# A change to a kernel

A Trainium2 kernel in raw Bass. Each change is traced through the code before it is run; then its result is given, and at the end why.

## The inputs

From the reference program:

~~~python
kernel_name = 'mk_macaron_d1_jaxref_r4_0d79b4'
~~~

The reference program's inputs, by name, type and shape:

~~~text
L0_attn_x: float32 [8, 512, 256]
L0_attn_Wk: float32 [64, 256]
L0_attn_bk: float32 [64]
L0_attn_Wv: float32 [256, 256]
L0_attn_bv: float32 [256]
L0_attn_Wq: float32 [64, 256]
L0_attn_bq: float32 [64]
L0_attn_gamma: float32 [256]
L0_attn_beta: float32 [256]
L0_ffn_wqkv: float32 [2, 256, 1536]
L0_ffn_q_scale: float32 [2, 64]
L0_ffn_k_scale: float32 [2, 64]
L0_ffn_wo: float32 [2, 512, 256]
L0_ffn_ln_g: float32 [2, 256]
L0_ffn_ln_b: float32 [2, 256]
L0_ffn_w1: float32 [2, 256, 1364]
L0_ffn_b1: float32 [2, 1364]
L0_ffn_w2: float32 [2, 682, 256]
L0_ffn_b2: float32 [2, 256]
~~~

## The kernel

This version passes the check below. Parts that the changes do not touch are left out, as marked.

~~~python
import numpy as np
import concourse.bass as bass
from concourse import mybir
from contextlib import ExitStack
F32 = mybir.dt.float32
F32R = mybir.dt.float32r
BF16 = mybir.dt.bfloat16
ALU = mybir.AluOpType
ACT = mybir.ActivationFunctionType
AX = mybir.AxisListType
P = 128
B, N, D = 8, 512, 256
DEPTH, HEADS, DH = 2, 8, 64
INNER = HEADS * DH
WINDOW = 128
HID = int(D * 4 * 2 / 3)
DS = 64
NT = N // P
KT = D // P
PAIRS = HEADS // 2
MT = -(-HID // P)
# ... lines 22 to 24 left out
TTT_LR = 0.01
LN_EPS = 1e-5
LAYERS = 2 * DEPTH
PT_BANK = (4, 5, 3, 4)
# ... lines 29 to 34 stand in the diff
        def sb(name, shape, dt=F32):
            return ctx.enter_context(nc.sbuf_tensor(name, shape, dt))
        credits = {}
        def sem(name, credit=1):
            made = ctx.enter_context(nc.semaphore(name))
            credits[id(made)] = (made, credit)
            return made
        def at(which, count):
            value = count + credits[id(which)][1]
            return max(value, 1) if isinstance(value, int) else value
        HL = 2
        def under(name, words):
            with nc.sbuf_tensor(name, [P, words], F32) as made:
                return made
        Y = sb("Y", [P, B * NT, D])
# ... lines 50 to 56 stand in the diff
        b1 = sb("b1", [P, DEPTH, 2, MT])
# ... lines 58 to 62 left out
        m_hT = under("mid_hT", HL * KT * (N + 1))
        hT = sb("hT", [P, HL, KT * (N + 1)], F32R)
        sq = sb("sq", [P, 2, INNER])
        ssk = sb("ssk", [P, HEADS])
        ssq = sb("ssq", [P, HEADS])
        ssg = sb("ssg", [P, 2, HEADS])
# ... lines 69 to 78 stand in the diff
        nb = sb("nb", [P, HEADS])
# ... lines 80 to 83 left out
        m_oT = under("mid_oT", HL * PAIRS * P)
        oT = sb("oT", [P, HL, PAIRS, P], F32R)
        h2 = sb("h2", [P, NT, D])
        m_h2T = under("mid_h2T", HL * KT * (N + 1))
        h2T = sb("h2T", [P, HL, KT * (N + 1)], F32R)
# ... lines 89 to 91 left out
        rs = sb("rs", [P, 2, 5])
# ... lines 93 to 104 stand in the diff
        s_const = sem("constants_ready", 0)
# ... lines 106 to 118 left out
        w1_loaded, w2_loaded = sem("w1_loaded", 0), sem("w2_loaded", 0)
        qrot, krot = sem("qrot"), sem("krot")
        qt_ps, kt_ps = sem("qt_ps"), sem("kt_ps")
        qt_hi, qt_lo, kt_hi, kt_lo, v_sb = sem("qt_hi"), sem("qt_lo"), sem("kt_hi"), sem("kt_lo"), sem("v_sb")
# ... lines 123 to 137 left out
        h2t_hi, h2t_lo = sem("h2t_hi"), sem("h2t_lo")
# ... lines 139 to 144 stand in the diff
        DP = D // 2
        def columns(buf, part, lo, n):
            return buf[:, part, :].rearrange("p (k c) -> p k c", k=KT)[:, :, lo:lo + n]
        def shifted(buf, part, k, lo, n):
            return buf[:, part, k * N + lo:k * N + lo + n]
        def place(hd):
            return 4 * (hd // 4) + 2 * (hd % 2) + hd // 2 % 2
        def idx(L, b, t):
            return 4 * b + (32 * L + t)
# ... lines 154 to 161 left out
        def flat(ap, lo, n):
            names = "abcde"[:len(ap.shape) - 1]
            return ap.rearrange("p " + " ".join(names) + " -> p (" + " ".join(names) + ")")[:, lo:lo + n]
        def cut(ap, n):
            return ap.rearrange("p (a c) -> p a c", a=n)
        x_in = A["x"].rearrange("b (t p) d -> p b t d", p=P)
        x_out = A["out"].rearrange("b (t p) d -> p b t d", p=P)
        xw_loaded = [sem("xw0_loaded", 0), sem("xw1_loaded", 0)]
        xo_loaded, xo_mixed, xo_stored = sem("x_out_loaded", 0), sem("x_out_mixed"), sem("x_out_stored", 0)
        pair = range(2)
# ... lines 172 to 205 stand in the diff
            return ap.unsqueeze(1).to_broadcast([P, n, ap.shape[-1]])
        def msem(name):
            return sem("mid_" + name, 0)
        def msems(name):
            return [msem(f"{name}{i}") for i in pair]
        T_W = msem("constants")
        t_stored = [msems(f"x_stored{par}_") for par in range(2)]
        t_loaded = [msems(f"x_loaded{par}_") for par in range(2)]
        t_x, t_st, t_mv, t_va, t_rs, t_xz = (msem(k) for k in ("x", "stats", "moments", "var", "rstd", "x_and_z"))
        f_st, f_mv, f_va, f_rs = (msem("out_" + k) for k in ("stats", "moments", "var", "rstd"))
        t_h, t_zt_ps, t_zt = (msems(k) for k in ("h", "zT_ps", "zT"))
# ... lines 217 to 228 stand in the diff
        PIECES = (("wqkv", 1), ("wqkv", 0), ("wqkv", 2), ("wo", 0), ("w1", 0), ("w1", 1), ("w1", 2))
        W1_COLS = ((0, 512), (512, 1024), (1024, W1W))
        def piece_cols(name, j):
            return W1_COLS[j] if name == "w1" else (j * INNER, (j + 1) * INNER)
# ... lines 233 to 246 stand in the diff
            if name == "wo":
                return wo[:, part, :, :]
            lo, hi = piece_cols(name, j)
            return (wqkv if name == "wqkv" else w1)[:, :, part, lo:hi]
        raw_loaded = [sem(f"raw{i}_loaded", 0) for i in range(len(PIECES))]
        wp_hi, wp_lo = sem("piece_hi", 0), sem("piece_lo", 0)
# ... lines 253 to 261 left out
        def width(i):
            name, j, k = NEXT[i]
            lo, hi = piece_cols(name, j)
# ... lines 265 to 281 left out
        def _(e):
# ... lines 283 to 293 left out
            def load_wqkv(L):
# ... lines 295 to 297 left out
                for c, used in ((1, k_ps), (0, q_ps), (2, v_ps)):
                    e.wait_ge(used, at(used, 32 * L))
                    for k in range(KT):
                        e.dma_start(wqkv[:, k, :, c * INNER:(c + 1) * INNER].bitcast(F32), view[:, k, :, c, :]).then_inc(wqkv_loaded[c], 16)
                e.wait_ge(rotq, at(rotq, 32 * L))
                e.dma_start(rot[:, :, :, :].rearrange("p t f d -> p (t f d)"), rot_s[L % 2]).then_inc(rot_loaded, 16)
            def load_rest(L):
                dd = L % 2
                e.wait_ge(nx_stored, at(nx_stored, 16 * len(NEXT)))
                stats_moved(L - 1, B - 1)
                e.wait_ge(wo_ps, at(wo_ps, 32 * L))
# ... lines 309 to 319 stand in the diff
                name, j = PIECES[i]
                src = A[name][0].rearrange("(k p) n -> p k n", p=P)
                if name != "wo":
                    lo, hi = piece_cols(name, j)
                    src = src[:, :, lo:hi]
# ... lines 325 to 329 left out
            def load_next(i):
# ... lines 331 to 334 left out
                else:
                    lo, hi = piece_cols(name, j)
                    e.dma_start(next_part(i, 1), A[name][1, k * P:(k + 1) * P, lo:hi]).then_inc(nx_loaded, 16)
            def store_next(i):
# ... lines 339 to 342 left out
                else:
                    lo, hi = piece_cols(name, j)
# ... lines 345 to 354 left out
            def load_out(b):
                if b == 0:
                    for i in pair:
                        for par in range(2):
# ... lines 359 to 365 stand in the diff
            def load_mid(p, i):
                e.dma_start(x_mid[p % 2][i], x_in[:, 2 * p + i, :, :]).then_inc(t_loaded[p % 2][i], 16)
            def mid_entry(L, b):
                stats_moved(L, b)
                e.wait_ge(kt_ps, at(kt_ps, idx(L, b, NT - 1) + 1))
                e.wait_ge(qt_ps, at(qt_ps, idx(L, b, NT - 1) + 1))
# ... lines 372 to 388 left out
            def sequence(L, b, last=False):
# ... lines 390 to 396 left out
                if last and L + 1 < LAYERS:
                    load_wqkv(L + 1)
                move_stats(L, b, 2, st_moved[1])
# ... lines 400 to 406 stand in the diff
                    load_next(i)
                if L == LAYERS - 1 and last:
                    load_out(b)
                move_stats(L, b, 3, st_moved[1])
                if L % 2 and b == 0:
                    stats_moved(L, b)
                    load_w2(L)
# ... lines 414 to 425 stand in the diff
                    load_rest(L + 1)
                if L == LAYERS - 1 and b:
# ... lines 428 to 433 left out
            load_x(0)
# ... lines 435 to 440 stand in the diff
            mid_stage()
# ... lines 442 to 447 left out
        def _(e):
# ... lines 449 to 473 left out
            def XB(L, b, t):
                n, dd = idx(L, b, t), L % 2
                e.wait_ge(xa_done, at(xa_done, n + 1))
                e.wait_ge(xf_done, at(xf_done, n - 1))
                e.tensor_tensor(xb[:, t % 2, :], xt(Y, b, t), b2[:, dd, :], ALU.add).then_inc(xb_done, 1)
# ... lines 479 to 482 left out
            def LN(L, b, half):
# ... lines 484 to 489 stand in the diff
                    if prev:
                        XB(*prev, t)
# ... lines 492 to 494 left out
                        A1(*ahead, (L, b, 0) if t == 2 else None)
# ... lines 496 to 504 stand in the diff
                    e.wait_ge(late_const, at(late_const, LATE_CONST))
                for L in range(DEPTH * ps, DEPTH * ps + DEPTH):
                    first, last = L == DEPTH * ps, L == DEPTH * ps + DEPTH - 1
                    sequence(L, 0, None if first else (L - 1, B - 1), (L, 1))
                    for b in range(1, B - 1):
# ... lines 510 to 524 left out
            def out_rstd(p, i):
                k = 2 * p + i
                e.wait_ge(f_va, at(f_va, k + 1))
                if p:
                    e.wait_ge(s_ln, at(s_ln, 32 + 4 * (k - 1)))
                e.tensor_tensor(rs0[:, i, :], va0[:, i, :], small[:, 0:1].to_broadcast([P, NT]), ALU.pow).then_inc(f_rs, 1)
                e.wait_ge(f_rs, at(f_rs, 2 * k + 1))
                e.tensor_tensor(off2[:, i, :], rs0[:, i, :], neg2[:, i, :], ALU.mult).then_inc(f_rs, 1)
# ... lines 533 to 562 left out
            for p in range(B // 2):
# ... lines 564 to 569 stand in the diff
            def A0(L, b, t):
# ... lines 571 to 573 left out
                e.activation(columns(hT, 0, t * P, P), cut(bank[2][:, 0:D], KT), ACT.Copy).then_inc(ht_hi, 1)
            def A1(L, b, t):
# ... lines 576 to 581 left out
                e.activation(sq[:, 1, :], bank[1][:, :], ACT.Square).then_inc(sqq, 1)
                e.wait_ge(v_ps, at(v_ps, m + 1))
                e.wait_ge(pv_ps, at(pv_ps, m - 2))
                e.activation(v[:, t, :], bank[2][:, :], ACT.Copy).then_inc(v_sb, 1)
            def A2(L, b, t):
                m = idx(L, b, t)
                e.wait_ge(kt_ps, at(kt_ps, m + 1))
# ... lines 589 to 595 stand in the diff
                e.wait_ge(nb_done, at(nb_done, 4 * n + j + 1))
# ... lines 597 to 643 left out
            def G(L, b, half, i):
                job, mt = 6 * half + i, JOBS[i]
                if L < DEPTH and b == 0 and job == 0:
                    e.wait_ge(b1_step, at(b1_step, (2, 8)[L]))
                    e.wait_ge(wp_lo, at(wp_lo, len(PIECES)))
                e.wait_ge(w1_ps, at(w1_ps, 12 * b + (96 * L + job + 1)))
                e.wait_ge(u_done, at(u_done, 12 * b + (96 * L + job - 1)))
                if mt < MT - 1:
                    e.activation(gg[:, job % 2, :], bank[job % 4][:, 256:512], ACT.Gelu,
                                 bias=b1[:, L % 2, 1, mt:mt + 1]).then_inc(gelu_done, 1)
# ... lines 654 to 659 stand in the diff
                    ahead2 = (L, b, t + 2) if t < NT - 2 else nxt and (*nxt, t - 2)
# ... lines 661 to 676 left out
                e.wait_ge(st_done, at(st_done, idx(L, b, 3) + 1))
# ... lines 678 to 687 stand in the diff
                    if L == DEPTH and b == 1 and mt < NT:
# ... lines 689 to 694 stand in the diff
                    split_hi(1)
# ... lines 696 to 737 left out
            def mid_pair(p):
# ... lines 739 to 741 left out
                for f in range(2):
                    e.wait_ge(t_kq_ps, at(t_kq_ps, 2 * p + f + 1))
                    e.activation(kqT[:, f, :], bank[KQ_BANK[f]][:, :], ACT.Identity, bias=tv[:, 2 * KT + f:2 * KT + f + 1]).then_inc(t_kq, 1)
                e.wait_ge(t_kn_ps, at(t_kn_ps, p + 1))
                for i in pair:
                    m = e.activation(vk[i][:, :, D:D + DS], bank[KQ_BANK[0]][:, :].rearrange("p (c i d) -> p i c d", c=NT, i=2)[:, i, :, :], ACT.Copy)
                m.then_inc(t_kn, 1)
                for i in pair:
# ... lines 750 to 756 stand in the diff
                        e.wait_ge(t_p_ps[i], at(t_p_ps[i], (LV + 1) * p + l + 1))
                        e.activation(mx[i][rows, :, :].rearrange("p c k -> p (c k)"), bank[LP_BANK[i]][rows, 0:256], ACT.Copy).then_inc(t_p[i], 1)
                    if more and l in (3, 4):
                        mid_zT(p + 1, l - 3)
                for i in pair:
                    e.wait_ge(t_i_ps[i], at(t_i_ps[i], TI * p + TI))
                    e.activation(wholeT[i][0:64, :, 64:P], cut(bank[LUT_BANK[i]][0:64, 0:256], NT), ACT.Copy, scale=-1.0).then_inc(t_q[i], 1)
# ... lines 764 to 805 left out
        def _(e):
# ... lines 807 to 834 left out
            def A2(L, b, t, i):
                m = idx(L, b, t)
                src, added, done = ((kr, krot, kt_ps), (qr, qrot, qt_ps))[i]
                e.wait_ge(added, at(added, m + 1))
                for p in range(PAIRS):
                    mm = e.transpose(bank[i][:, p * P:(p + 1) * P], src[:, p * P:(p + 1) * P], ident[:, :])
                mm.then_inc(done, 1)
            def S(L, b, t, half, more):
                n = idx(L, b, t)
                banks = (2 * half, 2 * half + 1)
                slots = slice(0, 2) if t else slice(0, 1)
# ... lines 846 to 848 left out
                for j in banks:
# ... lines 850 to 853 left out
                    if t == 0:
                        e.wait_ge(u_done, at(u_done, 12 * b + (96 * L + j - 3)))
                for s_ in range(2):
                    p = 2 * half + s_
                    for i, (lq, lk) in enumerate(((0, 0), (0, 1), (1, 0))):
# ... lines 859 to 865 stand in the diff
                n = idx(L, b, t)
                bk = PT_BANK[j]
# ... lines 868 to 874 left out
                for g in range(2):
                    for w in range(2 if t else 1):
                        mm = e.transpose(bank[bk][:, (2 * g + w) * P:(2 * g + w + 1) * P],
# ... lines 878 to 920 left out
            def W1(L, b, half, i, more):
# ... lines 922 to 941 left out
                for g in range(2 if mt < MT - 1 else 1):
                    for k in range(KT):
                        mm = split_product(bank[job % 4][:, g * 256:(g + 1) * 256],
# ... lines 945 to 947 left out
            def beta():
                e.wait_ge(late_const, at(late_const, LATE_CONST))
                for i in range(4, len(PIECES)):
                    lo, hi = piece_cols(*PIECES[i])
                    e.wait_ge(raw_loaded[i], at(raw_loaded[i], 32 if i == 6 else 16))
                    for k in range(KT):
                        for c in range(lo // P, hi // P):
                            mm = e.matmul(bank[7][:, 12 * k + c:12 * k + c + 1], raw_w1(PIECES[i][1], k)[:, c * P - lo:c * P - lo + P],
                                          lnb[:, 0, k:k + 1], start=True, stop=True)
                mm.then_inc(beta_ps, 1)
            def next_beta(i, b):
                name, j, k = NEXT[i]
                if name == "w1":
                    lo, hi = piece_cols(name, j)
# ... lines 962 to 964 left out
                    for c in range((hi - lo) // P):
                        mm = e.matmul(bank[7][:, c:c + 1], next_part(i, 1)[:, c * P:c * P + P], lnb[:, 1, k:k + 1], start=True, stop=True)
# ... lines 967 to 998 stand in the diff
                        A1(*ahead)
# ... lines 1000 to 1027 left out
                for mt in range(MT):
                    W1(L, b, 1, mt, bool(nxt))
                    if mt == 1:
                        for i in next_pieces(L, b)[1:2]:
                            next_beta(i, b)
            def transformer(ps):
                if ps:
                    e.wait_ge(t_y, at(t_y, 2 * B))
                    e.wait_ge(s_zero, at(s_zero, 1))
                A0(DEPTH * ps, 0, 0)
                A1(DEPTH * ps, 0, 0)
                A0(DEPTH * ps, 0, 1)
                A2(DEPTH * ps, 0, 0, 0)
                A2(DEPTH * ps, 0, 0, 1)
                for L in range(DEPTH * ps, DEPTH * ps + DEPTH):
                    first, last = L == DEPTH * ps, L == DEPTH * ps + DEPTH - 1
                    sequence(L, 0, None if first else (L - 1, B - 1), (L, 1))
                    for b in range(1, B - 1):
# ... lines 1046 to 1052 stand in the diff
                e.wait_ge(t_h[i], at(t_h[i], p + 1))
                for k in range(KT):
                    if i:
                        e.wait_ge(t_zt[0], at(t_zt[0], 2 * p + k + 1))
                    elif p:
# ... lines 1058 to 1063 left out
            def mid_v(p, i):
                for c in range(NT):
                    bk = V_BANK[i][c // 2]
# ... lines 1067 to 1116 left out
            def mid_levels(p):
                for l in range(LV):
                    for i in pair:
                        if l == 0:
                            e.wait_ge(t_v[0], at(t_v[0], 2 * p + i + 1))
                        else:
                            e.wait_ge(t_m[i], at(t_m[i], (LV - 1) * p + l))
                        e.wait_ge(t_i[i], at(t_i[i], TI * p + (2 * l if l else 1)))
                        blocks(LP_BANK[i], 0, m_up[i][l % 2] if l else m_first[i], inv[i]).then_inc(t_p_ps[i], 1)
                    for i in pair:
                        e.wait_ge(t_p[i], at(t_p[i], (LV + 1) * p + l + 1))
# ... lines 1128 to 1134 stand in the diff
                        blocks(LUT_BANK[i], 0, mx[i], invT[i]).then_inc(t_i_ps[i], 1)
                    if p + 1 < B // 2 and l in (2, 3):
                        mid_zT(p + 1, l - 2)
                for i in pair:
                    e.wait_ge(t_i[i], at(t_i[i], TI * p + 2 * LV))
# ... lines 1140 to 1142 left out
                for i in pair:
                    e.wait_ge(t_p[i], at(t_p[i], (LV + 1) * p + LV + 1))
                    e.wait_ge(t_i[i], at(t_i[i], TI * p + TI))
                    for c in range(NT):
                        m = e.matmul(bank[LUT_BANK[i]][0:64, 64 * c:64 * c + 64], mx[i][64:P, c, :], wholeT[i][64:P, c, 64:P], start=True, stop=True)
                    m.then_inc(t_i_ps[i], 1)
            def mid_memory(p):
                more = p + 1 < B // 2
                def errors(c):
# ... lines 1152 to 1158 stand in the diff
                            e.wait_ge(t_tv, at(t_tv, 8 * p + n - 3))
                        e.matmul(bank[ERR_BANK[n % 4]][:, 0:w], wholeT[i][:, c, :], vk[i][:, c, 0:w], start=True, stop=True).then_inc(t_tv_ps, 1)
# ... lines 1161 to 1227 left out
        def _(e):
            def A0(L, b, t):
                m = idx(L, b, t)
                e.wait_ge(ht_hi, at(ht_hi, m + 1))
                e.tensor_tensor(columns(hT, 1, t * P, P), cut(bank[2][:, 0:D], KT), columns(hT, 0, t * P, P), ALU.subtract).then_inc(ht_lo, 1)
            def A1(L, b, t, LN_of=None):
# ... lines 1234 to 1236 left out
                if m == 0:
# ... lines 1238 to 1243 stand in the diff
                        (sqk, rotk, kr_step, ssk, ssk_done, guard_k), (sqq, rotq, qrot, ssq, ssq_done, guard_q))):
                    f = 2 * (1 - i)
# ... lines 1246 to 1252 stand in the diff
                    e.tensor_tensor(heads(t2[:, i, :]), heads(bank[i][:, :])[:, :, ::-1, :],
# ... lines 1254 to 1260 stand in the diff
            def A2(L, b, t):
                m = idx(L, b, t)
# ... lines 1263 to 1269 stand in the diff
                if j == 0:
# ... lines 1271 to 1317 left out
            def LN_apply(L, b, half, first=0, end=5):
# ... lines 1319 to 1323 left out
                for c, t, k in (((4, 1, 1),) if half else ()) + ((0, 2 * half, 0), (1, 2 * half + 1, 0), (2, 2 * half, 1), (3, 2 * half + 1, 1)):
                    if not first <= c < end:
                        continue
                    cols = slice(k * DP, (k + 1) * DP)
# ... lines 1328 to 1340 stand in the diff
                e.wait_ge(xb_done, at(xb_done, n + 1))
                e.tensor_tensor(xt(Y, b, t), bank[bk][:, 0:D], xb[:, t % 2, :], ALU.add).then_inc(xf_done, 1)
            def mix(b, t):
                e.wait_ge(xf_done, at(xf_done, idx(LAYERS - 1, b, t) + 1))
# ... lines 1345 to 1401 left out
            def sequence(L, b, prev, nxt):
                for t in range(NT):
# ... lines 1404 to 1436 left out
                    if prev:
                        W2(*prev, t)
# ... lines 1439 to 1442 left out
                for mt in range(MT):
# ... lines 1444 to 1455 stand in the diff
                    if L == LAYERS - 1 and b and mt < NT:
# ... lines 1457 to 1622 left out
    half = np.arange(0, DH, 2, dtype=f)
# ... lines 1624 to 1638 left out
    before = np.where(j[:, :WINDOW] < i, f(FAR), f(0))
# ... lines 1640 to 1651 left out
def layouts(I):
# ... lines 1653 to 1658 left out
    full = (MT - 1) * P
# ... lines 1660 to 1662 left out
    out["w1"][..., full + 64:full + 64 + REST] = w1[:, :, 1, full:]
# ... lines 1664 to 1669 stand in the diff
    out["lng"] = g["L0_ffn_ln_g"].reshape(DEPTH, KT, P).transpose(2, 0, 1)
    out["lnb"] = g["L0_ffn_ln_b"].reshape(DEPTH, KT, P).transpose(2, 0, 1)
    b1 = np.zeros((DEPTH, 2, MT * P), np.float32)
    b1[:, :, :HID] = g["L0_ffn_b1"].reshape(DEPTH, 2, HID)
    b1[:, 0, full + 64:full + 64 + REST] = b1[:, 1, full:HID]
# ... lines 1675 to 1692 left out
    A = {n: nc.dram_tensor("in_" + n, a.shape, mybir.dt.from_np(a.dtype), kind="ExternalInput").ap() for n, a in arrays.items()}
# ... lines 1694 to 1697 left out
~~~

## The check

Each version is built for the chip and then run in the instruction-level simulator with its race detector on. The run must end, and the outputs must be finite and agree with the reference within bounds. A version can fail by a data race, a semaphore race, a deadlock, NaN or inf, wrong values, a read of memory that it has not written, or a refusal by the build. The simulator fills memory that was never written with NaN and refuses most reads of bytes that still belong to an earlier tile. The race detector takes semaphore waits and drains, with what follows from them, as order. Queue order serves between TensorE's matmuls and transposes, except in the row-tile case below; on another engine it does not order a compute instruction's write after an earlier compute instruction's read, whatever the distance. It also counts as data races, when nothing orders them, two engines on one PSUM bank and 32-partition quadrant, reads included; two matmuls from different row tiles of one tiling mode into one bank and quadrant; and two Pool instructions in which different Q7 cores both read or both write the same 16 partitions, the cores being counted from each operand's start partition. A wait on an engine's compute instruction covers its earlier compute instructions. Most reads of SBUF or PSUM bytes last written under another tensor's name are refused, padding included.

## Change 1, to the kernel above

~~~diff
--- before.py
+++ after.py
@@ -29,6 +29,7 @@
 REST = HID - (MT - 1) * P
 W1W = HP + (MT - 1) * P
 JOBS = (MT - 1, *range(MT - 1))
+UNITS = 3 * (MT - 1) + 2
 def build(nc, A):
     ctx = ExitStack()
     with ctx:
@@ -50,7 +51,9 @@
         wqkv = sb("wqkv", [P, KT, HL, 3 * INNER], F32R)
         wo = sb("wo", [P, HL, PAIRS, D], F32R)
         w1 = sb("w1", [P, KT, HL, W1W], F32R)
-        w2 = sb("w2", [P, MT, D])
+        w2h = sb("w2h", [P, MT, D], F32R)
+        m_w2l = under("raw_w2", MT * D)
+        w2l = sb("w2l", [P, MT, D], F32R)
         rot = sb("rot", [P, NT, 4, DH])
         lng = sb("lng", [P, DEPTH, KT])
         lnb = sb("lnb", [P, DEPTH, KT])
@@ -69,10 +72,10 @@
         r = sb("r", [P, NT, 2, HEADS])
         t1 = sb("t1", [P, 2, INNER])
         t2 = sb("t2", [P, 2, INNER])
-        kqr = sb("kqr", [P, 2, INNER])
-        kr, qr = kqr[:, 0, :], kqr[:, 1, :]
-        m_qT = under("mid_qT", HL * PAIRS * 2 * P)
-        qT = sb("qT", [P, HL, PAIRS, 2, P], F32R)
+        kr, qr = t1[:, 0, :], t1[:, 1, :]
+        gg, ut = (t2[:, i, :].rearrange("p (a c) -> p a c", a=2) for i in range(2))
+        m_qT = under("mid_qT", HL * PAIRS * P)
+        qT = sb("qT", [P, HL, PAIRS, P], F32R)
         m_kT = under("mid_kT", HL * PAIRS * 2 * P)
         kT = sb("kT", [P, HL, PAIRS, 2, P], F32R)
         v = sb("v", [P, NT, INNER])
@@ -93,12 +96,15 @@
         warm = sb("warm", [P, 2])
         lead = sb("lead", [P, 2])
         pick = sb("pick", [P, P])
-        gg = sb("gg", [P, 2, 2 * P])
-        uT = sb("uT", [P, 2, MT, 2 * P])
+        m_uTh = under("mid_uTh", 2 * MT * 2 * P)
+        uTh = sb("uTh", [P, 2, MT, 2 * P], F32R)
+        m_uTl = under("mid_uTl", 2 * (MT - 1) * 2 * P)
+        uTl = sb("uTl", [P, 2, MT - 1, 2 * P], F32R)
         xb = sb("xb", [P, 2, D])
         rot_s = nc.dram_tensor("rot_scaled", (DEPTH, P, NT * 4 * DH), F32).ap()
         wqkv_s = nc.dram_tensor("wqkv_split", (DEPTH, P, KT * HL * 3 * INNER), F32).ap()
         wo_s = nc.dram_tensor("wo_split", (DEPTH, P, HL * PAIRS * D), F32).ap()
+        w2_s = nc.dram_tensor("w2_split", (DEPTH, HL, P, MT * D), F32).ap()
         w1_s = nc.dram_tensor("w1_split", (DEPTH, P, KT * HL * W1W), F32).ap()
         bank = [ctx.enter_context(nc.psum_tensor(f"bank{i}", [P, 512], F32)) for i in range(8)]
         s_w = sem("weights_loaded", 0)
@@ -139,6 +145,8 @@
         w1_ps = sem("w1_ps", 12)
         gelu_done = sem("gelu_done")
         u_done = sem("u_done", 3)
+        u_hi, u_lo, u_rest = sem("u_hi"), sem("u_lo"), sem("u_rest", 0)
+        w2_hi, w2_lo, w2_stored = sem("w2_hi", 0), sem("w2_lo", 0), sem("w2_stored", 0)
         w2_ps = sem("w2_ps", 4)
         xb_done = sem("xb_done")
         xf_done = sem("xf_done", 4)
@@ -172,34 +180,32 @@
         LV = 5
         TI = 2 * LV + 1
         ROWS = (slice(0, 64), slice(64, P))
-        x_mid = [[cut(ap, NT) for ap in (flat(kqr[:, :, :], 0, 1024), flat(t2[:, :, :], 0, 1024))],
+        x_mid = [[cut(ap, NT) for ap in (flat(t1[:, :, :], 0, 1024), flat(sq[:, :, :], 0, 1024))],
                  [cut(ap, NT) for ap in (flat(pT[:, :, :, :], 1024, 1024), flat(h2[:, :, :], 0, 1024))]]
         hn = [cut(flat(pr[:, :, :], 1024 * i, 1024), NT) for i in pair]
-        z_T = [cut(m_qT[:, 1024 * i:1024 * i + 1024], KT) for i in pair]
-        kqT = cut(flat(t1[:, :, :], 0, 1024), 2)
-        vk = [cut(m[:, 0:NT * (D + DS)], NT) for m in (m_hT, m_h2T)]
-        err = [cut(flat(uT[:, :, :, :], 1280 * i, NT * (D + DS)), NT) for i in pair]
-        step = flat(uT[:, :, :, :], 2560, 512)
+        z_T = [cut(m[:, 0:1024], KT) for m in (m_qT, m_hT)]
+        kqT = cut(m_h2T[:, 0:1024], 2)
+        vk = [cut(m_uTl[:, 1280 * i:1280 * i + NT * (D + DS)], NT) for i in pair]
+        err = [cut(m_uTh[:, 1280 * i:1280 * i + NT * (D + DS)], NT) for i in pair]
+        step = m_uTh[:, 2560:3072]
         a_up = [cut(flat(h[:, :, :], 512 * i, N), NT) for i in pair]
-        state = cut(m_h2T[:, 1280:1280 + 3 * D], 3)
+        state = cut(m_h2T[:, 1024:1024 + 3 * D], 3)
         n_up = [cut(flat(pT[:, :, :, :], 256 * i, NT * 64), NT) for i in pair]
         n_quad = [cut(flat(pT[:, :, :, :], 512 + 256 * i, NT * 64), NT) for i in pair]
         start = [m.rearrange("p (c f k) -> p c f k", c=NT, f=3) for m in (m_oT[:, 0:768], m_hT[:, 1280:2048])]
         inv, invT, m_first = ([m[:, :, f, :] for m in start] for f in range(3))
         wholeT = [cut(m_kT[:, 512 * i:512 * i + N], NT) for i in pair]
         mx = [cut(m_kT[:, 1024 + 256 * i:1280 + 256 * i], NT) for i in pair]
-        m_up = [[cut(flat(sq[:, :, :], 512 * i + 256 * par, 256), NT) for par in range(2)] for i in pair]
+        m_up = [[cut(flat(t2[:, :, :], 512 * i + 256 * par, 256), NT) for par in range(2)] for i in pair]
         mid = flat(v[:, :, :], 0, 1734)
         wv, tw, bv = cut(mid[:, 0:512], KT), cut(mid[:, 512:768], KT), mid[:, 768:1024]
         mask_first, mask_up, mask_level = cut(mid[:, 1024:1216], 3), mid[:, 1216:1280], cut(mid[:, 1280:1536], 4)
         mask_a, eye64, tv = mid[:, 1536:1664], mid[:, 1664:1728], mid[:, 1728:1734]
-        st1 = sb("st1", [P, 2, NT, 6])
-        mv1 = sb("mv1", [P, 2, NT, 2])
-        va1 = sb("va1", [P, 2, 2, NT])
-        neg1 = sb("neg1", [P, 2, NT])
-        rs1 = sb("rs1", [P, 2, 2, NT])
-        off1 = sb("off1", [P, 2, 2, NT])
-        up1 = sb("up1", [P, 2, NT])
+        st1 = m_oT[:, 768:816].rearrange("p (i t k) -> p i t k", i=2, t=NT)
+        mv1, va1, rs1, off1 = (m_oT[:, 816 + 16 * k:832 + 16 * k] for k in range(4))
+        mv1 = mv1.rearrange("p (i t k) -> p i t k", i=2, t=NT)
+        va1, rs1, off1 = (m.rearrange("p (i k t) -> p i k t", i=2, k=2) for m in (va1, rs1, off1))
+        neg1, up1 = (cut(m_oT[:, 880 + 8 * k:888 + 8 * k], 2) for k in range(2))
         neg2 = sb("neg2", [P, 2, NT])
         off2 = sb("off2", [P, 2, NT])
         def over_tiles(ap, n):
@@ -217,12 +223,12 @@
         t_kq_ps, t_kq, t_kn_ps, t_kn = (msem(k) for k in ("kq_ps", "kq", "kn_ps", "kn"))
         t_v_ps, t_v = msems("v_ps"), msems("v")
         t_kk_ps, t_a_ps = msem("kk_ps"), msem("a_ps")
-        t_g, t_qd, t_a, t_m = (msems(k) for k in ("masked", "quadrant", "a_masked", "level_masked"))
-        t_p_ps, t_p, t_i_ps, t_i, t_q = (msems(k) for k in ("mx_ps", "mx", "inverse_ps", "inverse", "inverse_quadrant"))
+        t_g, t_a, t_m = (msems(k) for k in ("masked", "a_masked", "level_masked"))
+        t_p_ps, t_p, t_i_ps, t_i, t_q = (msems(k) for k in ("mx_ps", "mx", "inverse_ps", "inverse", "quadrants"))
         t_tv_ps, t_tv, t_ag_ps, t_ag = (msem(k) for k in ("err_ps", "err", "step_ps", "step"))
         t_s_ps, t_s, t_y_ps, t_y = (msem(k) for k in ("state_ps", "state", "y_ps", "y"))
         s_lower = msem("lower_quadrant_zero")
-        s_zero = msem("hT_zero_again")
+        s_zero = msem("hT_and_rest_zero_again")
         KQ_BANK, V_BANK, KK_BANK, A_BANK = (0, 4), ((6, 3), (0, 1)), (7, 2), (4, 5)
         LP_BANK, LU_BANK, LUT_BANK = (6, 3), (7, 2), (4, 5)
         ERR_BANK, STEP_BANK, STATE_BANK, Y_BANK = (7, 2, 6, 3), 4, (5, 0, 4), ((7, 2), (5, 1))
@@ -233,14 +239,14 @@
         def raw_piece(i):
             name, j = PIECES[i]
             if name == "wqkv":
-                return cut(flat(uT[:, :, :, :], i * 1024, 1024), KT)
+                return cut(m_uTh[:, i * 1024:i * 1024 + 1024], KT)
             if name == "wo":
-                return cut(flat(w2[:, :, :], 0, PAIRS * D), PAIRS)
+                return cut(m_uTl[:, 0:PAIRS * D], PAIRS)
             return cut(flat((h, h2)[j][:, :, :], 0, 1024), KT)
         def raw_w1(j, k):
             lo, hi = W1_COLS[j]
             if j == 2:
-                return flat((w2[:, 4:6, :], gg[:, :, :])[k], 0, hi - lo)
+                return m_uTl[:, 1024 + k * (hi - lo):1024 + (k + 1) * (hi - lo)]
             return raw_piece(4 + j)[:, k, :]
         def split_piece(i, part):
             name, j = PIECES[i]
@@ -309,11 +315,18 @@
                 e.dma_start(wo[:, :, :, :].rearrange("p s a n -> p (s a n)").bitcast(F32), wo_s[dd]).then_inc(wo_loaded, 16)
                 e.wait_ge(w1_ps, at(w1_ps, 96 * L))
                 e.dma_start(w1[:, :, :, :].rearrange("p k s n -> p (k s n)").bitcast(F32), w1_s[dd]).then_inc(w1_loaded, 16)
-                if L % DEPTH and dd == 0:
-                    load_w2(L)
             def load_w2(L):
                 e.wait_ge(w2_ps, at(w2_ps, 32 * L))
-                e.dma_start(w2[:, :, :], A["w2"][L % 2].rearrange("(k p) n -> p k n", p=P)).then_inc(w2_loaded, 16)
+                e.wait_ge(w2_stored, at(w2_stored, 32 * min(L, DEPTH)))
+                if L < DEPTH:
+                    e.dma_start(cut(m_w2l, MT), A["w2"][L].rearrange("(k p) n -> p k n", p=P)).then_inc(w2_loaded, 16)
+                else:
+                    for part, to in enumerate((w2h, w2l)):
+                        e.dma_start(to[:, :, :].rearrange("p k n -> p (k n)").bitcast(F32), w2_s[L % 2, part]).then_inc(w2_loaded, 16)
+            def store_w2(L):
+                e.wait_ge(w2_lo, at(w2_lo, 3 * (L + 1)))
+                for part, made in enumerate((w2h, w2l)):
+                    e.dma_start(w2_s[L, part], made[:, :, :].rearrange("p k n -> p (k n)").bitcast(F32)).then_inc(w2_stored, 16)
             def load_x(b):
                 e.dma_start(Y[:, NT * b:NT * b + NT, :], x_in[:, b, :, :]).then_inc(xw_loaded[b % 2], 16)
             def load_raw(i):
@@ -359,7 +372,7 @@
                             e.wait_ge(t_stored[par][i], at(t_stored[par][i], 16 * 2))
                 if b == B - 1:
                     e.wait_ge(xo_loaded, at(xo_loaded, 16 * b))
-                    e.wait_ge(qrot, at(qrot, idx(LAYERS - 1, b, NT - 1) + 1))
+                    e.wait_ge(qt_ps, at(qt_ps, idx(LAYERS - 1, b, NT - 1) + 1))
                 elif b:
                     e.wait_ge(xo_stored, at(xo_stored, 16 * b))
                 e.dma_start(out_buffer(b), x_out[:, b, :, :]).then_inc(xo_loaded, 16)
@@ -400,7 +413,6 @@
                 if L == 0 and b == 0:
                     e.wait_ge(wp_lo, at(wp_lo, len(PIECES)))
                     e.wait_ge(b1_step, at(b1_step, 2))
-                    e.dma_start(w2[:, :, :], A["w2"][0].rearrange("(k p) n -> p k n", p=P)).then_inc(w2_loaded, 16)
                 for i in next_pieces(L, b)[0:1]:
                     if b:
                         e.wait_ge(nx_stored, at(nx_stored, 16 * i))
@@ -414,12 +426,14 @@
                 for i in next_pieces(L, b)[1:2]:
                     stats_moved(L, b)
                     e.wait_ge(nx_loaded, at(nx_loaded, 16 * i))
-                    e.wait_ge(qrot, at(qrot, idx(L, b + 1, 0) + 1))
+                    e.wait_ge(qt_ps, at(qt_ps, idx(L, b + 1, 0) + 1))
                     load_next(i)
                 for i in next_pieces(L, b):
                     store_next(i)
                 if L == 0:
                     store_layer0(b)
+                if L < DEPTH and b == 4:
+                    store_w2(L)
                 if L == DEPTH - 1 and last:
                     mid_entry(L, b)
                 if last and L + 1 < LAYERS:
@@ -435,6 +449,7 @@
             for i in range(len(PIECES)):
                 load_raw(i)
             load_x(1)
+            load_w2(0)
             e.wait_ge(rot_scaled, at(rot_scaled, 2))
             e.dma_start(rot_s[1], rot_other.rearrange("p t d -> p (t d)")).then_inc(split_stored, 16)
             transformer(0)
@@ -484,6 +499,10 @@
                 w = 4 + half
                 e.wait_ge(s_pln, at(s_pln, 2 * b + (16 * L + half + 1)))
                 e.tensor_tensor(rs[:, half, 0:w], vare[:, half, 0:w], small[:, 0:1].to_broadcast([P, w]), ALU.pow).then_inc(rs_done, 1)
+            def U_lo(L, b, half, i):
+                job, f = 6 * half + i, 8 * L + b
+                e.wait_ge(u_hi, at(u_hi, 12 * f + job + 1))
+                e.tensor_tensor(uTl[:, half, JOBS[i], :], ut[:, job % 2, :], uTh[:, half, JOBS[i], :], ALU.subtract).then_inc(u_lo, 1)
             def sequence(L, b, prev, nxt):
                 for t in range(NT):
                     ahead = (L, b, t + 1) if t < NT - 1 else nxt and (*nxt, 0)
@@ -496,9 +515,11 @@
                     if L == 0 and t == 0 and b < B - 1:
                         entry_rstd(b + 1)
                 LN(L, b, 1)
-                if L == DEPTH and b == 0:
-                    for i in pair:
-                        out_rstd(B // 2 - 1, i)
+                for half in range(2):
+                    for i in range(1, MT):
+                        U_lo(L, b, half, i)
+                        if L == DEPTH and b == 0 and half and i in (3, 5):
+                            out_rstd(B // 2 - 1, i // 3 - (i == 3))
             def transformer(ps):
                 A1(DEPTH * ps, 0, 0)
                 if ps == 0:
@@ -564,6 +585,8 @@
                 mid_pair(p)
             e.wait_ge(t_s_ps, at(t_s_ps, 3 * B // 2))
             e.memset(hT[:, :, N:N + 1].bitcast(F32), 0.0).then_inc(s_zero, 1)
+            e.wait_ge(t_y, at(t_y, 2 * B))
+            e.memset(uTh[:, :, MT - 1, :].bitcast(F32), 0.0).then_inc(s_zero, 1)
             transformer(1)
         @block.scalar
         def _(e):
@@ -589,7 +612,7 @@
                 e.wait_ge(s_ps, at(s_ps, 4 * m))
                 e.activation(kT[:, 0, :, t % 2, :], cut(bank[0][:, :], PAIRS), ACT.Copy).then_inc(kt_hi, 1)
                 e.wait_ge(qt_ps, at(qt_ps, m + 1))
-                e.activation(qT[:, 0, :, t % 2, :], cut(bank[1][:, :], PAIRS), ACT.Copy).then_inc(qt_hi, 1)
+                e.activation(qT[:, 0, :, :], cut(bank[1][:, :], PAIRS), ACT.Copy).then_inc(qt_hi, 1)
             def S(L, b, t, j):
                 n = idx(L, b, t)
                 wide = 2 * WINDOW if t else WINDOW
@@ -654,6 +677,19 @@
                 else:
                     e.activation(gg[0:REST, job % 2, :], bank[job % 4][64:64 + REST, 0:256], ACT.Gelu,
                                  bias=b1[64:64 + REST, L % 2, 0, mt:mt + 1]).then_inc(gelu_done, 1)
+            def U_hi(L, b, job):
+                half, i = divmod(job, MT)
+                mt, f = JOBS[i], 8 * L + b
+                e.wait_ge(u_done, at(u_done, 12 * f + job + 1))
+                if i == 0:
+                    e.wait_ge(w2_ps, at(w2_ps, idx(L, b, 0) + 2 * half - 2))
+                if L == DEPTH and b == 0 and job == 0:
+                    e.wait_ge(s_zero, at(s_zero, 2))
+                rows = P if mt < MT - 1 else REST
+                e.activation(uTh[0:rows, half, mt, :], ut[0:rows, job % 2, :], ACT.Copy).then_inc(u_hi, 1)
+            def split_w2_hi(L, k):
+                e.wait_ge(w2_loaded, at(w2_loaded, 16 * (L + 1)))
+                e.activation(w2h[:, 2 * k:2 * k + 2, :], cut(m_w2l, MT)[:, 2 * k:2 * k + 2, :], ACT.Copy).then_inc(w2_hi, 1)
             def sequence(L, b, prev, nxt):
                 for t in range(NT):
                     ahead = (L, b, t + 1) if t < NT - 1 else nxt and (*nxt, 0)
@@ -678,10 +714,15 @@
                 move_first_halves(e, 3, st_moved[1])
                 for mt in range(MT):
                     G(L, b, 0, mt)
+                    if mt:
+                        U_hi(L, b, mt - 1)
                     if mt == 4:
                         H2T(L, b, 1)
                 for mt in range(MT):
                     G(L, b, 1, mt)
+                    U_hi(L, b, MT + mt - 1)
+                    if L < DEPTH and b == 0 and 1 <= mt <= 3:
+                        split_w2_hi(L, mt - 1)
                     if mt == 0:
                         for i in next_pieces(L, b)[1:2]:
                             next_hi(i)
@@ -689,6 +730,7 @@
                         for i in pair:
                             out_norm(B // 2 - 1, mt // 2, 2 * (mt % 2) + i)
                 table(ACT.Exp)
+                U_hi(L, b, 2 * MT - 1)
             def transformer(ps):
                 if ps == 0:
                     split_hi(0)
@@ -750,7 +792,7 @@
                     if more:
                         mid_h(p + 1, i)
                     e.wait_ge(t_g[i], at(t_g[i], 2 * p + 2))
-                    e.activation(n_quad[i][0:64, :, :], cut(bank[KK_BANK[i]][0:64, :], NT)[:, :, 64:P], ACT.Copy, scale=TTT_LR).then_inc(t_qd[i], 1)
+                    e.activation(n_quad[i][0:64, :, :], cut(bank[KK_BANK[i]][0:64, :], NT)[:, :, 64:P], ACT.Copy, scale=TTT_LR).then_inc(t_q[i], 1)
                 for l in range(LV + 1):
                     for i in pair:
                         rows = ROWS[1] if l == LV else slice(0, P)
@@ -859,7 +901,7 @@
                         for g in range(2):
                             rows = slice(64 * g, 64 * g + 64)
                             out = bank[2 * half + g][:, :].rearrange("p (h w k) -> p h w k", h=2, w=2)[:, s_, slots, :]
-                            m = e.matmul(out, qT[rows, lq, p, t % 2, :], kT[rows, lk, p, slots, :], start=(i == 0), stop=(i == 2), skip_group_check=True)
+                            m = e.matmul(out, qT[rows, lq, p, :], kT[rows, lk, p, slots, :], start=(i == 0), stop=(i == 2), skip_group_check=True)
                             if s_ == 1 and i == 2:
                                 m.then_inc(s_ps, 1)
             def PT(L, b, t, j):
@@ -967,32 +1009,42 @@
                     mm.then_inc(beta_ps, 1)
             def W2(L, b, t, lo, hi, bk=7):
                 n = idx(L, b, t)
+                f, half = 8 * L + b, t // 2
                 if L == 0 and t == 0 and lo == 0:
                     e.wait_ge(b1_step, at(b1_step, 2 + (0, 0, 0, 0, 2, 4, 6, 6)[b]))
                 if lo == 0:
-                    if t == 0:
-                        e.wait_ge(w2_loaded, at(w2_loaded, 16 * L + 16))
-                    e.wait_ge(u_done, at(u_done, 12 * b + (96 * L + 6 * (t // 2) + 6)))
+                    if t == 0 and L < DEPTH:
+                        e.wait_ge(w2_lo, at(w2_lo, 3 * (L + 1)))
+                    elif t == 0:
+                        e.wait_ge(w2_loaded, at(w2_loaded, 32 * L))
+                    e.wait_ge(u_hi, at(u_hi, 12 * f + 6 * half + 6))
+                    e.wait_ge(u_lo, at(u_lo, 10 * f + 5 * half + 5))
+                    e.wait_ge(u_rest, at(u_rest, 2 * f + half + 1))
                     if bk == 7:
                         e.wait_ge(xf_done, at(xf_done, n))
-                for mt in range(lo, hi):
-                    rows = P if mt < MT - 1 else REST
-                    mm = e.matmul(bank[bk][:, 0:D], uT[0:rows, t // 2, mt, (t % 2) * P:(t % 2 + 1) * P],
-                                  w2[0:rows, mt, :], start=(mt == 0), stop=(mt == MT - 1))
-                if hi == MT:
+                cols = slice((t % 2) * P, (t % 2 + 1) * P)
+                for unit in range(lo, hi):
+                    mt, i = divmod(unit, 3)
+                    if mt < MT - 1:
+                        left, right = (uTh, uTh, uTl)[i][:, half, mt, cols], (w2h, w2l, w2h)[i][:, mt, :]
+                    else:
+                        rows = (64 + REST, REST)[i]
+                        left, right = uTh[0:rows, half, mt, cols], (w2h, w2l)[i][0:rows, mt, :]
+                    mm = e.matmul(bank[bk][:, 0:D], left, right, start=(unit == 0), stop=(unit == UNITS - 1))
+                if hi == UNITS:
                     mm.then_inc(w2_ps, 1)
             def sequence(L, b, prev, nxt):
                 for t in range(NT):
                     ahead = (L, b, t + 1) if t < NT - 1 else nxt and (*nxt, 0)
                     ahead2 = (L, b, t + 2) if t < NT - 2 else nxt and (*nxt, t - 2)
-                    cuts = ((0, 3, 4, 5, MT), (0, 4, 4, 5, MT), (0, 4, 4, 5, MT), (0, 3, 3, 4, MT))[t]
+                    cuts = ((0, 9, 12, 14, UNITS), (0, 11, 11, 14, UNITS), (0, 11, 11, 14, UNITS), (0, 8, 8, 11, UNITS))[t]
                     def fill(k):
-                        lo = cuts[k] + (t == 0 and k == 0)
+                        lo = cuts[k] + 3 * (t == 0 and k == 0)
                         if prev and lo < cuts[k + 1]:
                             W2(*prev, t, lo, cuts[k + 1])
                     S(L, b, t, 0, bool(nxt))
                     if t == 0 and prev:
-                        W2(*prev, t, 0, 1)
+                        W2(*prev, t, 0, 3)
                     S(L, b, t, 1, bool(nxt))
                     fill(0)
                     if ahead:
@@ -1046,7 +1098,7 @@
                         sequence(L, b, (L, b - 1), (L, b + 1))
                     sequence(L, B - 1, (L, B - 2), None if last else (L + 1, 0))
                 for t in range(NT):
-                    W2(L, B - 1, t, 0, MT, 7 - t)
+                    W2(L, B - 1, t, 0, UNITS, 7 - t)
                     if ps == 0 and 0 < t < NT - 1:
                         mid_zT(0, t - 1)
             def mid_zT(p, i):
@@ -1128,7 +1180,7 @@
                         e.wait_ge(t_i[i], at(t_i[i], TI * p + 2 * l + 1))
                         if l == 0:
                             e.wait_ge(t_g[i], at(t_g[i], 2 * p + 2))
-                            e.wait_ge(t_qd[i], at(t_qd[i], p + 1))
+                            e.wait_ge(t_q[i], at(t_q[i], 2 * p + 1))
                         blocks(LU_BANK[i], 0, invT[i], mx[i]).then_inc(t_i_ps[i], 1)
                         if l == 0:
                             e.wait_ge(t_a[i], at(t_a[i], p + 1))
@@ -1152,7 +1204,7 @@
                     for i in pair:
                         n, w = 2 * c + i, D + DS if c else D
                         if c == 0:
-                            e.wait_ge(t_q[i], at(t_q[i], p + 1))
+                            e.wait_ge(t_q[i], at(t_q[i], 2 * p + 2))
                         if c % 2 == 0:
                             e.wait_ge(t_v[i], at(t_v[i], 2 * p + c // 2 + 1))
                         if n > 3:
@@ -1238,6 +1290,9 @@
                     e.wait_ge(rot_scaled, at(rot_scaled, 2))
                 if L == 0 and b and t == 1:
                     e.wait_ge(nx_stored, at(nx_stored, 16 * 2 * b))
+                if t == 1:
+                    e.wait_ge(u_hi, at(u_hi, 12 * (8 * L + b)))
+                    e.wait_ge(u_lo, at(u_lo, 10 * (8 * L + b)))
                 def heads(ap):
                     return ap.rearrange("p (h c j) -> p h c j", h=HEADS, c=2)
                 for i, (squared, rotated, added, sums, summed, read) in enumerate((
@@ -1246,7 +1301,7 @@
                     e.wait_ge(squared, at(squared, m + 1))
                     e.wait_ge(read, at(read, m))
                     e.tensor_reduce(sums[:, :], sq[:, i, :].rearrange("p (h d) -> p h d", h=HEADS), AX.X, ALU.add).then_inc(summed, 1)
-                    e.wait_ge(added, at(added, m))
+                    e.wait_ge((kt_ps, qt_ps)[i], at((kt_ps, qt_ps)[i], m))
                     e.tensor_tensor(t1[:, i, :].rearrange("p (h d) -> p h d", h=HEADS),
                                     bank[i][:, :].rearrange("p (h d) -> p h d", h=HEADS),
                                     rot[:, t, f:f + 1, :].to_broadcast([P, HEADS, DH]), ALU.mult)
@@ -1254,7 +1309,6 @@
                                     rot[:, t, f + 1:f + 2, :].to_broadcast([P, HEADS, DH]).rearrange("p h (c j) -> p h c j", c=2),
                                     ALU.mult).then_inc(rotated, 1)
                     e.wait_ge(rotated, at(rotated, m + 1))
-                    e.wait_ge((kt_ps, qt_ps)[i], at((kt_ps, qt_ps)[i], m))
                     e.tensor_tensor((kr, qr)[i], t1[:, i, :], t2[:, i, :], ALU.add).then_inc(added, 1)
                     if LN_of and i == 0:
                         LN_moments(*LN_of)
@@ -1263,7 +1317,7 @@
                 e.wait_ge(kt_hi, at(kt_hi, m + 1))
                 e.tensor_tensor(kT[:, 1, :, t % 2, :], cut(bank[0][:, :], PAIRS), kT[:, 0, :, t % 2, :], ALU.subtract).then_inc(kt_lo, 1)
                 e.wait_ge(qt_hi, at(qt_hi, m + 1))
-                e.tensor_tensor(qT[:, 1, :, t % 2, :], cut(bank[1][:, :], PAIRS), qT[:, 0, :, t % 2, :], ALU.subtract).then_inc(qt_lo, 1)
+                e.tensor_tensor(qT[:, 1, :, :], cut(bank[1][:, :], PAIRS), qT[:, 0, :, :], ALU.subtract).then_inc(qt_lo, 1)
             def S(L, b, t, j):
                 n = idx(L, b, t)
                 wide = 2 * WINDOW if t else WINDOW
@@ -1328,13 +1382,23 @@
                     e.tensor_scalar(h2[:, t, cols], xt(Y, b, t)[:, cols], mv[:, half, c, 0:1], rs[:, half, c:c + 1],
                                     ALU.subtract, ALU.mult).then_inc(h2n_done, 1)
             def U(L, b, half, i):
-                job, mt = 6 * half + i, JOBS[i]
+                job, mt, f = 6 * half + i, JOBS[i], 8 * L + b
                 e.wait_ge(gelu_done, at(gelu_done, 12 * b + (96 * L + job + 1)))
-                if i == 0:
-                    e.wait_ge(w2_ps, at(w2_ps, idx(L, b, 0) + 2 * half - 2))
+                e.wait_ge(u_hi, at(u_hi, 12 * f + job - 1))
+                if i < 2:
+                    e.wait_ge(u_lo, at(u_lo, 10 * f + 5 * half - 1 + i))
+                elif i > 2:
+                    e.wait_ge(u_lo, at(u_lo, 10 * f + 5 * half + i - 2))
                 rows = P if mt < MT - 1 else REST
-                e.scalar_tensor_tensor(uT[0:rows, half, mt, :], bank[job % 4][0:rows, 0:256], b1[0:rows, L % 2, 0, mt:mt + 1],
+                e.scalar_tensor_tensor(ut[0:rows, job % 2, :], bank[job % 4][0:rows, 0:256], b1[0:rows, L % 2, 0, mt:mt + 1],
                                        gg[0:rows, job % 2, :], ALU.add, ALU.mult).then_inc(u_done, 1)
+            def U_rest(L, b, half):
+                e.wait_ge(u_hi, at(u_hi, 12 * (8 * L + b) + 6 * half + 1))
+                e.tensor_tensor(uTh[64:64 + REST, half, MT - 1, :], ut[0:REST, 0, :], uTh[0:REST, half, MT - 1, :], ALU.subtract).then_inc(u_rest, 1)
+            def split_w2_lo(L, k):
+                e.wait_ge(w2_hi, at(w2_hi, 3 * L + k + 1))
+                cols = slice(2 * k, 2 * k + 2)
+                e.tensor_tensor(w2l[:, cols, :], cut(m_w2l, MT)[:, cols, :], w2h[:, cols, :], ALU.subtract).then_inc(w2_lo, 1)
             def W2(L, b, t, bk=7):
                 n = idx(L, b, t)
                 e.wait_ge(w2_ps, at(w2_ps, n + 1))
@@ -1444,12 +1508,17 @@
                     U(L, b, 0, mt)
                     if mt == 1:
                         LN_moments(L, b, 1)
+                        U_rest(L, b, 0)
                     if mt == 2:
                         LN_apply(L, b, 1)
                     if mt == 4:
                         H2T(L, b, 1)
                 for mt in range(MT):
                     U(L, b, 1, mt)
+                    if mt == 1:
+                        U_rest(L, b, 1)
+                    if L < DEPTH and b == 0 and mt > 2:
+                        split_w2_lo(L, mt - 3)
                     for i in next_pieces(L, b)[mt:mt + 1]:
                         next_beta(i)
                         next_lo(i)
@@ -1664,6 +1733,7 @@
     out["w1"][..., HP:] = w1[:, :, 1, :full]
     out["w2"] = np.zeros((DEPTH, HP, D), np.float32)
     out["w2"][:, :HID] = g["L0_ffn_w2"]
+    out["w2"][:, full + 64:full + 64 + REST] = g["L0_ffn_w2"][:, full:]
     sw = np.r_[DH // 2:DH, 0:DH // 2]
     qs, ks = g["L0_ffn_q_scale"], g["L0_ffn_k_scale"]
     out["qks"] = np.broadcast_to(np.stack([qs, qs[:, sw], ks, ks[:, sw]], 1).reshape(1, -1), (P, DEPTH * 4 * DH))
~~~

### Trace

1. The hunks in order.
 - UNITS = 3*(MT-1)+2. With HID=682, MT=6 and REST=42, UNITS=17.
 - w2 becomes w2h, plus w2l allocated over `raw_w2` (m_w2l).
 - kqr goes; kr, qr move into t1; gg and the new ut are views of t2; qT loses its t%2 slot.
 - uT becomes uTh (over `mid_uTh`) and uTl (over `mid_uTl`); a DRAM tensor w2_s is added.
 - New semaphores: u_hi, u_lo, u_rest, w2_hi, w2_lo, w2_stored.
 - Mid-stage views move; t_qd is folded into t_q; raw pieces move to m_uTh and m_uTl.
 - Sync queue: load_w2 and store_w2 change, and some qrot waits become qt_ps.
 - Pool: U_lo, a second memset counted on s_zero, out_rstd moved.
 - Scalar: U_hi, split_w2_hi. Tensor: W2 in 17 units. Vector: waits in A1, the U ring, U_rest, split_w2_lo.
 - Host: w2's REST rows are copied a second time, to rows 64..105 of its last block.

2. w2 counts. For L<2 each load adds 16, so layers 0 and 1 reach 16 and 32; `split_w2_hi` waits for `16 * (L + 1)`, which matches. Layer 2 adds two loads, reaching 64, and W2 waits for `32 * L` = 64; layer 3 reaches 96 and waits for 96. Stores give 32 per layer, and load_w2(1) waits for w2_stored 32 and w2_ps 32, so layer 0's parts are stored and read before m_w2l is overwritten. `split_w2_lo` reads m_w2l and writes w2l on the same columns, element by element, and w2_hi orders the scalar read before it. This closes.

3. t_q now has two increments per pair: the n_quad copy, then the wholeT copy. Waits are `2 * p + 1` and `2 * p + 2`. Both come from ScalarE in that order, so the counts match.

4. kr in t1. The add writes t1 over its own input on equal indices. The next tile's t1 write waits on kt_ps or qt_ps at m, after the transpose has read kr or qr, which implies the add is complete. t2's read by that add is covered as well. This closes.

5. qT without its slot. Scalar's qt_hi write waits on qt_ps and `e.wait_ge(s_ps, at(s_ps, 4 * m))`, so all score matmuls of the previous tile have read qT; vector's low write follows qt_hi. This closes.

6. t2 shared by A1, gg and ut. The A1 wait at t==1 requires u_hi 12f and u_lo 10f, covering all twelve high copies and all ten low subtractions of the previous sequence. A high copy follows u_done, so gg has been read too. U_lo counts: five per half, i=1..5, ten per sequence. These agree.

7. The ut ring in U, two slots, slot = job % 2. Readers of a slot are U_hi (scalar), U_lo (Pool, for i≥1) and, for i=0, U_rest (vector): `ut[0:REST, 0, :]`. Job 0 writes slot 0 and job 1 slot 1. Job 2 (half 0, i=2) rewrites slot 0. Its waits are gelu_done for job 2 and `e.wait_ge(u_hi, at(u_hi, 12 * f + job - 1))`, that is one high copy, job 0's. The u_lo branches are `if i < 2` and `elif i > 2`; i=2 takes neither. For i=3 the wait is u_lo count 1, job 1's low subtraction, which is right for slot 1.

8. Is U_rest's read of slot 0 ordered before job 2's write? Vector's program in half 0 is U(0), U(1), LN_moments, `U_rest(L, b, 0)`, U(2). U_rest increments u_rest; the only wait on u_rest printed is W2's in TensorE, `e.wait_ge(u_rest, at(u_rest, 2 * f + half + 1))`, in the following sequence or the tail of the pass.
 Job 2's gelu_done comes from G(2), which waits on w1_ps and on u_done up to job 1. U(1) is issued before U_rest, so its completion says nothing of U_rest. u_hi of job 0 is what U_rest itself waited for. No chain contains U_rest's completion.
 The check states that on engines other than TensorE queue order does not order a write after an earlier read. The bytes overlap: partitions 0..41, slot 0, 256 words. Half 1 has the same shape, U_rest(1) against job 8, at least where nothing stands between them. So U_rest's read and U(0,2)'s write are an unordered pair from sequence (0,0) on.

9. uTh's padding. W2 unit 15 uses `rows = (64 + REST, REST)[i]` = 106 rows of uTh[.., mt=5]. U_hi writes rows 0..41 and U_rest rows 64..105; rows 42..63 need another writer. The memset `uTh[:, :, MT - 1, :]` runs only before transformer(1). In layer 0 the two blocks, words 1280..1535 and 2816..3071, were last written by the raw wqkv DMAs as m_uTh, words 0..3071. uTh is a new name, so every mention of it stands in the diff, and none of them zeroes it for pass 0. The host rows 42..63 of w2 are zero, so the product would be finite and unchanged, but the read is of bytes last written under another tensor's name. This would be refused as well, at W2 of (0,0), which runs in sequence (0,1), later than step 8.

10. New operands. U_rest has both SBUF inputs starting at partition 0 and its output at 64, so the inputs share a quadrant, as the Trainium skill's Vector page asks. Scalar and Pool touch no new forbidden memory; U_lo reads SBUF only. The second s_zero count reaches 2 after t_y, and U_hi waits for 2 before layer 2. SBUF grows by about 9728 - 8320 = 1408 words per partition, 5.5 KiB; the total cannot be formed from the printed lines.

11. Weighing. Two faults remain: the unguarded reuse of ut slot 0 behind U_rest, present on every schedule and met in the first feed-forward half of layer 0, and the padding rows 42..63 of uTh, read later by the first sequence's W2. The first to be met is the write after an unordered read, so the forecast is a data race, with the refused read as the alternative.

Verdict before the run: it fails with a data race (chance of passing: 5 in 100).

### Result

The version deadlocked.

~~~text
DeadlockException: Deadlock detected!
simulate(): machine quiescent with 27 timeline(s) still parked — deadlock:
  core 0 I-13560: parked on SemWait { wait: SyncWait { sync_type: semaphore, id: 142, ant_name: Some("pt_sb"), wait_mode: sem_ge_imm, wait_value: Some(2), wait_reg: None }, receive_overhead_ns: 29 }
  core 0 I-39125: parked on SemWait { wait: SyncWait { sync_type: semaphore, id: 144, ant_name: Some("o_hi"), wait_mode: sem_ge_imm, wait_value: Some(2), wait_reg: None }, receive_overhead_ns: 7 }
  core 0 I-4799: parked on SemWait { wait: SyncWait { sync_type: semaphore, id: 249, ant_name: Some("rot_and_split_stored"), wait_mode: sem_ge_imm, wait_value: Some(16), wait_reg: None }, receive_overhead_ns: 8 }
[cut]
~~~

## Trying a fix

The three printed lines, the rest being cut, show an early stall: `pt_sb` and `o_hi` at 2, `rot_and_split_stored` at 16, likely the first store counted there. The Sync queue now calls `load_w2(0)` before it stores `rot_s[1]`. There `32 * min(L, DEPTH)` is 0, `w2_stored` has credit 0, and `max(value, 1)` asks for 1. Only `store_w2(0)`, later on the same queue, could supply it. The new `w2_stored` wait set this off; step 2 checked it only for layer 1. The repair skips it for layer 0, which has no earlier store; `at` serves other waits. No other printed new wait asks for zero of a creditless semaphore. Steps 8 and 9 hold behind this: job 2 needs a wait on `u_rest`, and pass 0 needs the `uTh` padding zeroed.

~~~diff
--- before.py
+++ after.py
@@ -318,5 +318,6 @@
             def load_w2(L):
                 e.wait_ge(w2_ps, at(w2_ps, 32 * L))
-                e.wait_ge(w2_stored, at(w2_stored, 32 * min(L, DEPTH)))
+                if L:
+                    e.wait_ge(w2_stored, at(w2_stored, 32 * min(L, DEPTH)))
                 if L < DEPTH:
                     e.dma_start(cut(m_w2l, MT), A["w2"][L].rearrange("(k p) n -> p k n", p=P)).then_inc(w2_loaded, 16)
@@ -1388,7 +1389,11 @@
                 if i < 2:
                     e.wait_ge(u_lo, at(u_lo, 10 * f + 5 * half - 1 + i))
+                elif i == 2:
+                    e.wait_ge(u_rest, at(u_rest, 2 * f + half + 1))
                 elif i > 2:
                     e.wait_ge(u_lo, at(u_lo, 10 * f + 5 * half + i - 2))
                 rows = P if mt < MT - 1 else REST
+                if f == 0 and job == 0:
+                    e.memset(uTh[:, :, MT - 1, :].bitcast(F32), 0.0)
                 e.scalar_tensor_tensor(ut[0:rows, job % 2, :], bank[job % 4][0:rows, 0:256], b1[0:rows, L % 2, 0, mt:mt + 1],
                                        gg[0:rows, job % 2, :], ALU.add, ALU.mult).then_inc(u_done, 1)
~~~

Without the wait for 1, `load_w2(0)` can issue and the queue reaches the `rot_s[1]` store. `U_rest` precedes job 2 in both halves, so its count is attainable. The memset follows `gelu_done`, hence the `wp_lo` wait in `G`, and the first `u_done` covers it before `U_hi` writes. The risk lies in unprinted users of `t1`, `t2` and the moved mid-stage views, which the stall may have hidden; a pass is somewhat likelier than not. Chance of passing: 64 in 100.

The patched version passed the check.

The run confirms that the queue no longer stops; the patched version was not run on a chip. The patch cures the fault and keeps the whole change. The `u_rest` wait and the `memset` were not tested alone, so no run shows either to be needed. Neither can free a parked queue, so the pass speaks for the skipped wait. The printed lines of the message do not name `w2_stored`; that wait was found in the code. That the parked wait is on `split_stored` rests on a left-out line.

## Why change 1 failed

The deciding rule is the code's: the floor of 1 in `at` turns a count of nothing on a semaphore without credit into a wait for a real increment. Before the change, layer 0's `w2` load stood inside the first sequence and waited only for `wp_lo` and `b1_step`, and nothing was stored from `w2`. A chip would hang too, since the Trainium skill's page on debugging hangs lists unsatisfiable semaphore waits as a cause.

The trace in hindsight. Step 2 went wrong. It checked the waits of `load_w2` for L=1 ("load_w2(1) waits for w2_stored 32") and never put L=0 into the new wait, so step 11's count of two remaining faults left out the one that stops the run.

Step 8's unordered pair on `ut` slot 0 follows from the printed lines, but no run showed it: the queue stopped first, and the patched version already waits on `u_rest` there. Step 8 misread one count: `G` for job 2 waits for `u_done` up to job 0, not job 1, which leaves the pair unordered all the same. Step 6 does not mention `U_rest`, but holds: the last `u_hi` follows job 11's `u_done`, a vector instruction after `U_rest`, so the A1 wait covers that read.

Step 9's unwritten rows 42 to 63 in pass 0 were not shown by a run either. The patched version zeroes them on Vector before job 0, and the first `u_done` orders `U_hi` after it.

To carry over. When a change adds a semaphore wait whose count can be 0 on the first trip, put that trip through the helper that turns counts into values, and check that the increment it then asks for does not lie behind the wait itself, later on the same queue or through another queue that depends on it.
